# A change to a kernel

A Trainium2 kernel in raw Bass. Each change is traced through the code before it is run; then its result is given, and at the end why.

## The inputs

The reference program's inputs, by name, type and shape:

~~~text
L0_attn_x: float32 [8, 512, 256]
L0_attn_w_kv_down: float32 [256, 64]
L0_attn_w_kv_up_k: float32 [64, 256]
L0_attn_w_kv_up_v: float32 [64, 256]
L0_attn_w_q_down: float32 [256, 128]
L0_attn_w_q_up: float32 [128, 256]
L0_attn_w_k_rope: float32 [256, 16]
L0_attn_w_q_rope: float32 [256, 16]
L0_attn_w_out: float32 [256, 256]
L0_ffn_W1: float32 [1024, 256]
L0_ffn_W2: float32 [256, 1024]
L0_ffn_W3: float32 [1024, 256]
L0_c: float32 [8, 256]
L0_wmod: float32 [256, 1536]
~~~

## The kernel

This version passes the check below. Parts that the changes do not touch are left out, as marked.

~~~python
import concourse.bass as bass
from concourse import mybir
from contextlib import ExitStack
def adaln_block(nc, x_in, first_in, wmod, wq_in, wb_in, w1t, w3t, w2t, trig_in, hada_in, out):
    f32 = mybir.dt.float32
    f32r = mybir.dt.float32r
    ALU = mybir.AluOpType
    ACT = mybir.ActivationFunctionType
    AX = mybir.AxisListType
    P = 128
    B, S, D = x_in.shape
    TT = S // P
    DT = D // P
    HD = trig_in.shape[0] // 4
# ... lines 15 to 18 left out
    J = 4
# ... lines 20 to 22 left out
    PART = 2 * HD
# ... lines 24 to 32 left out
    MAXB, SCB, PVB, MISC = 0, 3, 6, 7
    GB, UB, OB = 0, 2, 4
    ctx = ExitStack()
    sem = lambda name: ctx.enter_context(nc.semaphore(name))
    sb = lambda name, shape, dt=f32: ctx.enter_context(nc.sbuf_tensor(name, shape, dt))
    flat = lambda t: t.rearrange("p a s -> p (a s)")
    with ctx:
        ps = ctx.enter_context(nc.psum_tensor("ps", [P, 8, 512], f32))
# ... lines 41 to 44 left out
        mod_t = sb("mod_t", [P, B, 8])
# ... lines 46 to 51 left out
        h_raw = sb("h_raw", [P, DT, S])
        h_hi, h_lo = sb("h_hi", [P, DT, S], f32r), sb("h_lo", [P, DT, S], f32r)
# ... lines 54 to 56 left out
        rope_c, rope_s = trig, sb("rope_s", [PART, S])
        r_hi, r_lo = sb("r_hi", [PART, S], f32r), sb("r_lo", [PART, S], f32r)
# ... lines 59 to 70 left out
        wkr_hi, wkr_lo = sb("wkr_hi", [P, DT, P], f32r), sb("wkr_lo", [P, DT, P], f32r)
        wq_hi, wq_lo = sb("wq_hi", [P, DT, D], f32r), sb("wq_lo", [P, DT, D], f32r)
        wb_hi, wb_lo = sb("wb_hi", [P, 4, D], f32r), sb("wb_lo", [P, 4, D], f32r)
        hada = wkr_raw[:, 0:P]
        y_gated = h_raw[:, :, :].rearrange("p a (t d) -> p (a t) d", d=D)
        y_last = attn[:, :, :].rearrange("p a (t d) -> p (a t) d", d=D)
        gate_sign, gate_row = inv[0:B, 0, :], inv[0:B, 1, :]
        def layer(*tensors):
            with ExitStack() as region:
                return [region.enter_context(nc.sbuf_tensor(*tensor)) for tensor in tensors]
# ... lines 81 to 84 left out
            ("w2_raw", [P, HT, D], f32), ("w2_mix", [P, HT, D], f32),
            ("w3_hi", [P, DT, HID], f32r), ("w3_lo", [P, DT, HID], f32r),
            ("w1_hi", [P, DT, HID], f32r), ("w1_lo", [P, DT, HID], f32r),
            ("w2_hi", [P, HT, D], f32r), ("w2_lo", [P, HT, D], f32r), ("hid_hi", [P, HT, S], f32r),
            ("w1_raw", [P, DT, HID], f32), ("w3_raw", [P, DT, HID], f32),
            ("silu_sb", [P, 2, S], f32), ("hid", [P, 2, S], f32))
        _, wmod_sb, wq_raw, wb_raw, _, hid_lo = layer(
            ("places_0_to_2", [P, (NG - 1) * J * 2 * S], f32), ("wmod_sb", [P, DT, 6 * D + 2 * D], f32),
            ("wq_raw", [P, 2 * D], f32), ("wb_raw", [P, 4 * D], f32), ("rest_of_probs", [P, 2 * J * S - 6 * D], f32),
            ("hid_lo", [P, HT, S], f32r))
        first_in_sb, wmod_a, wmod_b, wq_in_sb, wb_in_sb, trig_in_sb = (
            sem(n) for n in ("first_in_sb", "wmod_a", "wmod_b", "wq_in_sb", "wb_in_sb", "trig_in_sb"))
        x_first, x_second, x_rest, hada_sb = (sem(n) for n in ("x_first", "x_second", "x_rest", "hada_sb"))
        silu_c = sem("silu_c")
        mod_psum, mod_sb = sem("mod_psum"), sem("mod_sb")
# ... lines 100 to 105 stand in the diff
        max_full, max_free = sem("max_full"), sem("max_free")
        sc_full, exp_done = sem("sc_full"), sem("exp_done")
        pv_done, pv_copied, pv_parted = sem("pv_done"), sem("pv_copied"), sem("pv_parted")
        misc_full, tail_full = sem("misc_full"), sem("tail_full")
        kv_hi_done, kv_lo_done = sem("kv_hi_done"), sem("kv_lo_done")
        rope_mul, rope_added = sem("rope_mul"), sem("rope_added")
        rhi_done, rlo_done, rope_staged = sem("rhi_done"), sem("rlo_done"), sem("rope_staged")
        rope_copied = [sem(f"rope_copied{g}") for g in range(NG)]
        rope_half = sem("rope_half")
        hi_done, lo_done = sem("hi_done"), sem("lo_done")
        v_evac, v_ready = sem("v_evac"), sem("v_ready")
        stack_loaded = [sem(f"stack_loaded{g}") for g in range(NG)]
        neg_ready, max_loaded = sem("neg_ready"), sem("max_loaded")
        recip_done, norm_done = sem("recip_done"), sem("norm_done")
        inv_sent, inv_loaded = sem("inv_sent"), sem("inv_loaded")
        attn_hi_done, attn_lo_done = sem("attn_hi_done"), sem("attn_lo_done")
        gate_loaded, y_gated_done, x1_done = sem("gate_loaded"), sem("y_gated_done"), sem("x1_done")
        w_loaded = [sem(f"w_loaded{i}") for i in range(3)]
        w1_split, w3_split, w2_split = sem("w1_split"), sem("w3_split"), sem("w2_split")
        w1_hi_done, w3_hi_done, w2_hi_done = sem("w1_hi_done"), sem("w3_hi_done"), sem("w2_hi_done")
        fw_scaled, fw_stage = sem("fw_scaled"), sem("fw_stage")
        gate_full, up_full, silu_done, hid_done = (sem(n) for n in ("gate_full", "up_full", "silu_done", "hid_done"))
        hid_hi_done, hid_lo_done = sem("hid_hi_done"), sem("hid_lo_done")
        t_full = sem("t_full")
        out_full, out_free, res_done, stored = (sem(n) for n in ("out_full", "out_free", "res_done", "stored"))
        ROPE_PARTS = ((r_hi, r_hi), (r_hi, r_lo), (r_lo, r_hi))
        TASKS = [
            (0, "hT0", "ln"), (1, "hT1", "ln"), (2, "maxT1", "cur"), (3, "kvrope", "nxt"),
            (4, "q0", "nxt"), (5, "k0", "nxt"), (6, "maxT2", "cur"), (7, "v0", "nxt"), (7, "fw0", "ffn"),
            (8, "q1", "nxt"), (8, "fw1", "ffn"), (9, "k1", "nxt"), (9, "fw2", "ffn"), (10, "maxT3", "cur"),
            (11, "out0", "prev"), (12, "out1", "prev"), (13, "v1", "nxt"), (13, "fw3", "ffn"),
            (14, "maxT0", "nxt"),
        ]
        FIRST, SECOND = ("ln", "nxt"), ("cur", "ln", "nxt")
        MIDDLE, LAST = ("prev", "cur", "ln", "nxt"), ("prev", "cur", "ln", "ffn")
# ... lines 141 to 147 stand in the diff
                self.b, self.kinds = b, kinds
                self.prev, self.cur, self.nxt, self.ffn = (k in kinds for k in ("prev", "cur", "nxt", "ffn"))
                self.normalised = normalised or (b + 2, 0)
                self.tasks = [t for t in TASKS if t[2] in kinds]
            def bank(self, name):
                return FIRST_BANKS[name][0] if self.kinds == FIRST else MISC
            def at(self, step):
                return [t[1] for t in self.tasks if t[0] == step]
            def used(self, name):
                uses = lambda kinds: sum(t[2] in kinds for t in TASKS)
                here = [t[1] for t in self.tasks].index(name)
                if self.kinds == FIRST:
                    return here
                if self.kinds == SECOND:
                    return uses(FIRST) + here
                return self.b * uses(MIDDLE) + (uses(FIRST) + uses(SECOND) - uses(MIDDLE) + here)
        def bank_read(name, n):
            if name == "kvrope":
                return [(kv_lo_done, n + 1), (rope_mul, 2 * n + 2)]
# ... lines 167 to 169 left out
            if name[0] in "qk":
                return [(lo_done, 4 * n + (2 * i + (name[0] == "k") + 1))]
            kind, each = {"hT": (h_ready, DT), "v": (v_evac, 2), "out": (y_gated_done, 2), "maxT": (neg_ready, NG)}[name[:-1]]
            return [(kind, each * n + i + 1)]
        def task_before(k, name):
# ... lines 175 to 179 left out
            if k.kinds == FIRST:
                return None
            kinds = {SECOND: FIRST, MIDDLE: SECOND, LAST: MIDDLE}[k.kinds]
            before = [t for t in TASKS if t[2] in kinds][-1]
            return before[1], sequence[before[2]] - 1
        def on(engine, body):
            body(Body(-1, FIRST))
# ... lines 187 to 206 left out
        def wait(engine, semaphore, value):
            if not isinstance(value, int) or value > 0:
                engine.wait_ge(semaphore, value)
# ... lines 210 to 214 left out
        def terms_of(a, b):
            return ((a[0], b[0]), (a[1], b[0]), (a[0], b[1]))
# ... lines 217 to 226 left out
        def _(sp):
# ... lines 228 to 232 left out
            sp.dma_start(wb_raw[:, :], wb_in).then_inc(wb_in_sb, 16)
# ... lines 234 to 241 left out
            def stage_rope(n, sides):
                wait(sp, rlo_done, n + 1)
                wait(sp, rope_copied[NG - 1], n)
                for part, sources in enumerate(ROPE_PARTS):
                    for a in sides:
                        move(rope_rows[HD * part:HD * (part + 1), a, :], sources[a][a * HD:(a + 1) * HD, :], rope_staged)
            def load_stack(n, g, before, which=(0, 1, 2)):
                if before:
                    wait(sp, sc_full, TILES * (n - 1) + J * TT * (g + 1))
                wait(sp, lo_done, 2 * (2 * n + (g // 2 + 1)))
# ... lines 252 to 274 left out
            def body(k):
# ... lines 276 to 296 left out
                if k.kinds == FIRST:
# ... lines 298 to 313 left out
                if k.kinds == FIRST:
# ... lines 315 to 319 left out
                    sp.wait_ge(w_lo_done, 1)
# ... lines 321 to 338 left out
        def _(pe):
            def modulation(bank, chunks):
                for i, chunk in enumerate(chunks):
                    for t in range(DT):
                        col = chunk * D + t * P
                        for kt in range(DT):
                            last = nc.tensor.matmul(ps[:, bank, (i * DT + t) * B:(i * DT + t + 1) * B],
                                                    wmod_sb[:, kt, col:col + P], silu_ct[:, kt, :],
                                                    start=kt == 0, stop=kt == DT - 1)
                last.then_inc(mod_psum, 1)
            def warm_up(times):
                for _ in range(times):
                    nc.tensor.matmul(ps[:, MAXB, 0:first.shape[1]], ident, first[:, :], start=True, stop=True)
            def keep_warm(times):
                for _ in range(times):
                    nc.tensor.matmul(ps[:, PVB, :], wkr_hi[:, 0, :], h_hi[:, 0, :], start=True, stop=True)
            pe.wait_ge(first_in_sb, 16)
            warm_up(4)
            pe.wait_ge(silu_c, 1)
            pe.wait_ge(wmod_a, 16)
            modulation(MISC, (0, 1))
            def query_weights():
                pe.wait_ge(wq_in_sb, 16)
                for t in range(DT):
                    last = nc.tensor.matmul(ps[:, PVB, t * D:(t + 1) * D], wq_raw[:, t * P:(t + 1) * P],
                                            wq_raw[:, D:2 * D], start=True, stop=True)
                last.then_inc(wq_psum, 1)
            def later_modulation():
                pe.wait_ge(wmod_b, 16)
                modulation(SCB + 1, (3, 4))
            def raw_gates():
                pe.wait_ge(wmod_b, 16)
                pe.wait_ge(h_ready, 2)
                for i, chunk in enumerate((2, 5)):
                    for kt in range(DT):
                        last = nc.tensor.matmul(ps[0:B, SCB + 1, i * D:(i + 1) * D], silu_ct[:, kt, :],
                                                wmod_sb[:, kt, chunk * D:(chunk + 1) * D],
                                                start=kt == 0, stop=kt == DT - 1)
                last.then_inc(gate_psum, 1)
            def product(dst, pairs, n_terms, start=True):
                for i, (a, b) in enumerate(pairs):
                    last = nc.tensor.matmul(dst, a, b, start=start and i == 0, stop=i == n_terms - 1)
                return last
            def transposed(bank, n):
                for t in range(TT):
                    last = nc.tensor.transpose(ps[:, bank, t * P:(t + 1) * P], xn[:, t, n * P:(n + 1) * P], ident)
                return last
            def project_out(bank, n):
                for i in range(2):
                    tokens = slice((2 * n + i) * P, (2 * n + i + 1) * P)
                    pairs = [(a[:, kt, tokens], w[:, 2 + kt, :])
                             for a, w in terms_of((attn_hi, attn_lo), (wb_hi, wb_lo)) for kt in range(DT)]
                    last = product(ps[:, bank, i * D:(i + 1) * D], pairs, len(pairs))
                return last
            def prob_v(b, s):
                pg, pt = divmod(s, TT)
                wait(pe, exp_done, TILES * b + J * (s + 1))
                if pt == 0:
                    wait(pe, v_ready, NG * b + pg + 1)
                    wait(pe, pv_copied, NG * b + pg)
                for j in range(J):
                    last = nc.tensor.matmul(ps[2 * HD * j:2 * HD * (j + 1), PVB, :],
                                            v_ones[:, pt, J * pg + j, :, :].rearrange("p d o -> p (d o)"),
                                            probs[:, s % 2, j, :], start=pt == 0, stop=pt == TT - 1)
                last.then_inc(pv_done, 1)
            def task(k, name):
                bank = k.bank(name)
                for semaphore, count in FIRST_BANKS[name][1] if k.kinds == FIRST else bank_read(*task_before(k, name)):
                    wait(pe, semaphore, count)
                n = int(name[-1]) if name[-1].isdigit() else 0
                if name[:2] == "hT":
                    wait(pe, xn_done, 2 * (k.b + 2))
# ... lines 411 to 419 stand in the diff
                    last = product(ps[:, bank, :], pairs, len(pairs))
                elif name[0] == "k":
                    wait(pe, kv_lo_done, k.b + 2)
                    cols = slice(n * P, (n + 1) * P)
                    last = product(ps[:, bank, :], [(wb_hi[:, 0, cols], kv[:, :]), (wb_lo[:, 0, cols], kv[:, :])], 2)
                elif name[0] == "v":
                    for i in range(2):
                        tokens = slice((2 * n + i) * P, (2 * n + i + 1) * P)
                        last = product(ps[:, bank, i * D:(i + 1) * D],
                                       [(kv[:, tokens], wb_hi[:, 1, :]), (kv[:, tokens], wb_lo[:, 1, :])], 2)
                elif name[:4] == "maxT":
                    nb = k.b + 1 if n == 0 else k.b
                    wait(pe, max_free, TILES * nb + J * TT * (n + 1))
                    for t in range(TT):
                        last = nc.tensor.transpose(ps[0:J, bank, t * P:(t + 1) * P], maxima[n % 2][:, t, :], ident)
                elif name[:2] == "fw":
                    pe.wait_ge(hada_sb, 16)
                    pe.wait_ge(w_loaded[2], 16)
                    last = nc.tensor.matmul(ps[:, bank, :], hada[:, :], w2_raw[:, :, :].rearrange("p t d -> p (t d)")[:, n * S:(n + 1) * S],
                                            start=True, stop=True)
                else:
                    wait(pe, attn_lo_done, DT * k.b)
                    last = project_out(bank, n)
                last.then_inc(misc_full, 1)
            def body(k):
                if k.kinds == SECOND:
                    pe.wait_ge(ones_set, 16 * NG)
                    pe.wait_ge(consts, 2)
                    pe.wait_ge(mod_sb, 4)
                    pe.wait_ge(v_evac, 2)
                    pe.wait_ge(lo_done, 4)
                for s in range(STEPS):
                    g, kt = divmod(s, TT)
# ... lines 453 to 467 stand in the diff
                        pe.wait_ge(gate_sb, 1)
                        later_modulation()
                        pe.wait_ge(lo_done, 4)
                        keep_warm(6)
                    def max_tile(j):
                        n, mg, qt = ahead
                        if qt == 0 and j == 0:
                            wait(pe, stack_loaded[mg], LOADED * (n + 1))
                            wait(pe, rope_copied[mg], n + 1)
                        if k.kinds == FIRST and (mg, qt, j) == (0, 0, J // 2):
                            pe.wait_ge(rope_half, 1)
                        at = J * (TT * mg + qt) + j
                        tile = TILES * n + at
                        wait(pe, max_free, tile + (1 - max_ago[at]))
                        nc.tensor.matmul(ps[:, MAXB + max_turn[at], :], stack[mg][0:MROW, j, 0, qt * P:(qt + 1) * P],
                                         stack[mg][0:MROW, j, 1, :], start=True, stop=True).then_inc(max_full, 1)
                    def score_tile(j):
# ... lines 485 to 488 left out
                        nc.tensor.matmul(ps[:, SCB + sc_turn[at], :], stack[g][0:MROW + 1, j, 1, kt * P:(kt + 1) * P],
                                         stack[g][0:MROW + 1, j, 0, :], start=True, stop=True).then_inc(sc_full, 1)
                    for j, tile in ((0, max_tile), (0, score_tile), (1, max_tile), (1, score_tile), (2, max_tile),
# ... lines 492 to 501 left out
                        if tile is max_tile and ahead and k.kinds == FIRST:
                            keep_warm(1)
            on(pe, body)
            def body2(b, nxt):
                n = b + B
                wait(pe, h_hi_done, DT * (n + 1))
                wait(pe, h_lo_done, DT * (n + 1))
                first_body = isinstance(b, int) and b == 0
                for m in range(HT):
                    cols = slice(m * P, (m + 1) * P)
                    for bank, full, read, (w_hi, w_lo), split in (
# ... lines 513 to 517 left out
                        pairs = [(w[:, kt, cols], h[:, kt, :])
                                 for w, h in terms_of((w_hi, w_lo), (h_hi, h_lo)) for kt in range(DT)]
                        product(ps[:, bank + m % 2, :], pairs, len(pairs)).then_inc(full, 1)
                        if first_body and m == 0 and bank == GB:
                            prob_v(B - 1, STEPS - 1)
                    if first_body and m == TAIL_OUT_AT:
# ... lines 524 to 527 left out
                        for i, bank in enumerate((MISC, PVB)):
# ... lines 529 to 536 left out
                    pe.wait_ge(w2_split, DT)
                wait(pe, h_ready, DT * (n + 2) if nxt else DT * (n + 1))
                wait(pe, out_free, TT * b)
                for m in range(HT):
                    wait(pe, hid_hi_done, HT * b + m + 1)
                    wait(pe, hid_lo_done, HT * b + m + 1)
                    for t in range(TT):
                        rows = slice(t * P, (t + 1) * P)
                        for i, (h, w) in enumerate(terms_of((hid_hi, hid_lo), (w2_hi, w2_lo))):
                            last = nc.tensor.matmul(ps[:, OB + t, 0:D], h[:, m, rows], w[:, m, :],
                                                    start=m == 0 and i == 0, stop=m == HT - 1 and i == 2)
                        if m == HT - 1:
                            last.then_inc(out_full, 1)
            on2(pe, body2)
        @block.scalar
        def _(act):
# ... lines 553 to 560 stand in the diff
            def h_hi_part(n, i):
                wait(act, h_ready, DT * n + i + 1)
                nc.scalar.copy(h_hi[:, i, :], h_raw[:, i, :]).then_inc(h_hi_done, 1)
            def copy_pv(n, g):
                wait(act, pv_done, STEPS * n + TT * (g + 1))
                wait(act, pv_parted, 32 * (NG * n + g))
                nc.scalar.copy(pv_sb[:, :], ps[:, PVB, :]).then_inc(pv_copied, 1)
            def attn_hi_part(n, i):
                wait(act, norm_done, DT * n + i + 1)
                wait(act, y_gated_done, 2 * n)
                nc.scalar.copy(attn_hi[:, i, :], attn[:, i, :]).then_inc(attn_hi_done, 1)
            def body(k):
                for s in range(STEPS):
                    if k.kinds == FIRST and s == 3:
# ... lines 575 to 580 stand in the diff
                                                sources[1][HD:2 * HD, :].bitcast(f32)).then_inc(rope_staged, 16)
                        act.wait_ge(lo_done, 2)
                        for side in range(2):
                            to, source = content_part(0, 1, side)
                            nc.scalar.dma_start(to.bitcast(f32), source.bitcast(f32)).then_inc(stack_loaded[0], 16)
                    if k.kinds == FIRST and s == 10:
                        act.wait_ge(rope_staged, STAGED)
                        nc.scalar.copy(stack[0][0:3 * HD, J // 2:J, :, :],
                                       rope_rows.bitcast(f32).rearrange("p (o a) s -> p o a s", o=1)
                                       .to_broadcast([3 * HD, J // 2, 2, S])).then_inc(rope_half, 1)
                    for j in range(J):
                        if s % TT == 0 and j == J - 1:
                            if s == 0 and k.prev:
# ... lines 594 to 600 stand in the diff
                        if (s, j) == (6, 2) and k.prev:
                            attn_hi_part(k.b - 1, 1)
                        if (s, j) == (15, 2) and k.ffn:
                            attn_hi_part(k.b, 0)
                        if j == J // 2:
                            for name in k.at(s):
                                read_task(k, name)
                        if k.cur:
                            exponentials(k, s, j)
            def exponentials(k, s, j):
                wait(act, sc_full, TILES * k.b + J * s + j + 1)
                if j == 0:
                    wait(act, pv_done, STEPS * k.b + s - 1)
                nc.scalar.activation(probs[:, s % 2, j, :], ps[:, SCB + sc_turn[J * s + j], :], ACT.Exp, scale=SCALE).then_inc(exp_done, 1)
            def read_task(k, name):
                bank = k.bank(name)
                n = int(name[-1]) if name[-1].isdigit() else 0
                if name[:2] == "hT":
                    if n == 0:
                        wait(act, x1_done, 2 * (k.b - 1))
                        wait(act, h_lo_done, DT * (k.b + 1))
                        wait(act, lo_done, 4 * (k.b + 1))
# ... lines 623 to 628 stand in the diff
                    wait(act, misc_full, k.used(name) + 1)
                    nc.scalar.copy(kv[0:LAT, :], ps[0:LAT, bank, :]).then_inc(kv_hi_done, 1)
                elif name[0] in "qk":
                    wait(act, stack_loaded[2 * n + 1], LOADED * (k.b + 1))
                    wait(act, misc_full, k.used(name) + 1)
                    nc.scalar.copy(parts[:, n, Q_HI if name[0] == "q" else K_HI, :], ps[:, bank, :]).then_inc(hi_done, 1)
                elif name[0] == "v":
                    wait(act, v_ready, NG * (k.b + 1))
                    wait(act, misc_full, k.used(name) + 1)
                    nc.scalar.copy(v_new[:, 2 * n:2 * n + 2, :], ps[:, bank, :].rearrange("p (t d) -> p t d", t=2)).then_inc(v_evac, 1)
                elif name[:4] == "maxT":
                    nb = k.b + 1 if n == 0 else k.b
                    wait(act, max_loaded, 16 * (NG * nb + n))
                    wait(act, misc_full, k.used(name) + 1)
                    nc.scalar.activation(neg_max[:, :], ps[0:J, bank, :], ACT.Copy, scale=-1.0).then_inc(neg_ready, 1)
                    wait(act, neg_ready, NG * nb + n + 1)
                    nc.scalar.dma_start(max_row(n).bitcast(f32), neg_max[:, :].bitcast(f32)).then_inc(max_loaded, 16)
                elif name[:2] == "fw":
                    wait(act, misc_full, k.used(name) + 1)
                    nc.scalar.activation(w2_mix[:, :, :].rearrange("p t d -> p (t d)")[:, n * S:(n + 1) * S],
                                         ps[:, bank, :], ACT.Copy, scale=float(HID ** -0.5)).then_inc(fw_scaled, 1)
            on(act, body)
            copy_pv(B - 1, NG - 1)
            def body2(b, nxt):
                first_body = isinstance(b, int) and b == 0
                for m in range(HT + 1):
                    if m < HT:
                        wait(act, gate_full, HT * b + m + 1)
                        wait(act, hid_done, HT * b + m - 1)
                        nc.scalar.activation(silu_sb[:, m % 2, :], ps[:, GB + m % 2, :], ACT.Silu).then_inc(silu_done, 1)
                    if m >= 1:
                        wait(act, hid_done, HT * b + m)
                        nc.scalar.copy(hid_hi[:, m - 1, :], hid[:, (m - 1) % 2, :]).then_inc(hid_hi_done, 1)
                    if first_body and m == 4:
                        attn_hi_part(B - 1, 1)
                    if first_body and m in (1, 2):
                        half = slice((m - 1) * HT // 2, m * HT // 2)
                        act.wait_ge(fw_stage, 6)
                        nc.scalar.copy(w2_hi[:, half, :], w2_raw[:, half, :]).then_inc(w2_hi_done, 1)
# ... lines 668 to 683 left out
        def _(dve):
            def statistics(n, at, t):
                nc.vector.bn_stats(stats[:, t, :], x[:, at, t, :]).then_inc(stats_done, 1)
            def aggregates(n, n_mod=None):
                wait(dve, stats_done, TT * (n + 1))
                if n_mod is not None:
                    at, part = n_mod
                    nc.vector.tensor_copy(mod_now[:, :], mod_t[:, at, 4 * part:4 * part + 4]).then_inc(mod_copied, 1)
# ... lines 692 to 699 left out
            def modulation(half, bank):
                dve.wait_ge(mod_psum, half + 1)
                modp = ps[:, bank, 0:4 * B].rearrange("p (i b) -> p b i", b=B)
                for i in range(2):
                    nc.vector.tensor_scalar(mod_t[:, :, 4 * half + 2 * i:4 * half + 2 * i + 2], modp[:, :, 2 * i:2 * i + 2],
                                            float(i), None, ALU.add).then_inc(mod_sb, 1)
            dve.wait_ge(rstd_done, 1)
            for t in range(TT):
                last = nc.vector.tensor_scalar(xn[:, t, :], x[:, 0, t, :], mean_var[:, t, 0:1],
                                               rstd[:, t:t + 1], ALU.subtract, ALU.mult)
                if t % 2:
                    last.then_inc(xn_done, 1)
            modulation(0, MISC)
            def guarded_gates():
                dve.wait_ge(gate_psum, 1)
                gate_in, gate_tmp = ps[0:B, SCB + 1, :], ps[0:B, MAXB + 2, :]
                nc.vector.tensor_scalar(gate_tmp, gate_in, 0.0, 2.0, ALU.is_ge, ALU.mult).then_inc(gate_step, 1)
                dve.wait_ge(gate_step, 1)
                nc.vector.tensor_scalar(gate_sign, gate_tmp, -1.0, None, ALU.add).then_inc(gate_step, 1)
                dve.wait_ge(gate_step, 2)
                nc.vector.tensor_tensor(gate_tmp, gate_in, gate_sign, ALU.mult).then_inc(gate_step, 1)
                dve.wait_ge(gate_step, 3)
                nc.vector.scalar_tensor_tensor(out=gate_row, in0=gate_tmp, scalar=0.25, in1=gate_sign,
                                               op0=ALU.max, op1=ALU.mult).then_inc(gate_sb, 1)
            def layer_norm(n, at, part, t, modulated=False):
                if t < TT:
                    if t == 0:
                        wait(dve, h_ready, DT * n)
# ... lines 728 to 731 left out
                wait(dve, pv_parted, 32 * (NG * n + 2 * i + 2))
                nc.vector.reciprocal(sums[:, :, :], sums[:, :, :]).then_inc(recip_done, 1)
            def gate_attn(n, i, bank):
                if i == 0:
                    wait(dve, gate_loaded, 16 * (n + 1))
                ga = gate_now[:, :].rearrange("p (o d) -> p o d", o=1).to_broadcast([P, 2, D])
                nc.vector.tensor_tensor((y_last if n == B - 1 else y_gated)[:, 2 * i:2 * i + 2, :], ps[:, bank, :].rearrange("p (t d) -> p t d", t=2),
                                        ga, ALU.mult).then_inc(y_gated_done, 1)
            def butterfly(stage):
                h = 1 << stage
                src, dst = (w2_mix, w2_raw) if stage % 2 == 0 else (w2_raw, w2_mix)
                a, c = (v[:, :, :].rearrange("p (n two h) d -> p n two (h d)", two=2, h=h) for v in (src, dst))
                dve.wait_ge(*((fw_stage, 2 * stage) if stage else (fw_scaled, FW)))
                nc.vector.tensor_tensor(c[:, :, 0, :], a[:, :, 0, :], a[:, :, 1, :], ALU.add).then_inc(fw_stage, 1)
                nc.vector.tensor_tensor(c[:, :, 1, :], a[:, :, 0, :], a[:, :, 1, :], ALU.subtract).then_inc(fw_stage, 1)
# ... lines 747 to 753 stand in the diff
                    if k.kinds == FIRST and s == 10:
                        modulation(1, SCB + 1)
                    for j in range(J):
                        if j == J - 1:
                            for name in k.at(s):
                                read_task(k, name)
                        if max_at(k, s):
                            reduce_max(*max_at(k, s), j)
                        if k.nxt and (s, j) in NORMALISE_AT:
                            t = NORMALISE_AT.index((s, j))
                            if t == 0 and k.kinds == FIRST:
                                dve.wait_ge(x_second, 16)
                            if t == 0 and k.cur and k.normalised[1] == 0:
                                dve.wait_ge(x_rest, 16 * (k.b + 1))
                            layer_norm(k.b + 2, *k.normalised, t)
# ... lines 769 to 775 left out
                            dve.wait_ge(w_loaded[1], 16)
                        nc.vector.tensor_copy(w3_hi[:, s - 10, :], w3_raw[:, s - 10, :]).then_inc(w3_hi_done, 1)
                    if k.ffn and s in (14, 15):
                        butterfly(s - 14)
                    if k.ffn and s in (12, 13):
                        if s == 12:
                            dve.wait_ge(sc_full, TILES * k.b + J * TT * 3)
                            dve.wait_ge(w_loaded[0], 16)
                        nc.vector.tensor_copy(w1_hi[:, s - 12, :], w1_raw[:, s - 12, :]).then_inc(w1_hi_done, 1)
                        dve.wait_ge(w1_hi_done, s - 11)
                        nc.vector.tensor_tensor(w1_lo[:, s - 12, :], w1_raw[:, s - 12, :], w1_hi[:, s - 12, :].bitcast(f32), ALU.subtract).then_inc(w1_split, 1)
            def reduce_max(n, mg, qt, j):
                at = J * (TT * mg + qt) + j
                wait(dve, max_full, TILES * n + at + 1)
                nc.vector.tensor_reduce(out=maxima[mg % 2][:, qt, j:j + 1], in_=ps[:, MAXB + max_turn[at], :],
                                        axis=AX.X, op=ALU.max).then_inc(max_free, 1)
# ... lines 792 to 813 stand in the diff
                    if n == 0:
                        wait(dve, h_lo_done, DT * (k.b + 2))
                    gate_attn(k.b - 1, n, bank)
                elif name[0] in "qk":
                    order = 2 * n + (name[0] == "k")
                    hi, lo = (parts[:, n, i, :] for i in ((Q_HI, Q_LO) if name[0] == "q" else (K_HI, K_LO)))
                    wait(dve, stack_loaded[2 * n + 1], LOADED * (k.b + 1))
                    wait(dve, hi_done, 4 * (k.b + 1) + order + 1)
                    nc.vector.tensor_tensor(lo, ps[:, bank, :], hi.bitcast(f32), ALU.subtract).then_inc(lo_done, 1)
            on(dve, body)
            def body2(b, nxt):
                first_body = isinstance(b, int) and b == 0
                for m in range(HT + 1):
                    if first_body and m == TAIL_OUT_AT + 1:
                        for i, bank in enumerate((MISC, PVB)):
                            dve.wait_ge(tail_full, i + 1)
                            gate_attn(B - 1, i, bank)
                    if m < HT:
# ... lines 832 to 834 left out
                        nc.vector.tensor_tensor(hid[:, m % 2, :], ps[:, UB + m % 2, :], silu_sb[:, m % 2, :], ALU.mult).then_inc(hid_done, 1)
                    if m >= 1:
                        wait(dve, hid_hi_done, HT * b + m)
                        nc.vector.tensor_tensor(hid_lo[:, m - 1, :], hid[:, (m - 1) % 2, :],
                                                hid_hi[:, m - 1, :].bitcast(f32), ALU.subtract).then_inc(hid_lo_done, 1)
# ... lines 840 to 843 left out
                    if first_body and m == 4:
                        dve.wait_ge(w2_hi_done, 2)
                        half = slice(HT // 2, HT)
                        nc.vector.tensor_tensor(w2_lo[:, half, :], w2_raw[:, half, :], w2_hi[:, half, :].bitcast(f32), ALU.subtract).then_inc(w2_split, 1)
# ... lines 848 to 852 left out
                for t in range(TT):
                    wait(dve, out_full, TT * b + t + 1)
                    if t == 0:
                        wait(dve, res_done, TT * b)
                        wait(dve, gate_loaded, 16 * (B + b + 1))
                        if nxt:
                            wait(dve, h_lo_done, DT * (b + (B + 2)))
                    nc.vector.tensor_tensor(y_gated[:, t, :], ps[:, OB + t, 0:D], gate_now[:, :], ALU.mult).then_inc(out_free, 1)
            on2(dve, body2)
        @block.gpsimd
        def _(pool):
            nc.gpsimd.memset(v_ones[:, :, :, :, :], 1.0).then_inc(consts, 1)
            pool.wait_ge(consts, 2)
            def deviation(n):
                wait(pool, aggr_done, TT * (n + 1))
                wait(pool, xn_done, 2 * n)
                nc.gpsimd.tensor_tensor(var_eps[:, :], mean_var[:, :, 1], eps_c[:, :], ALU.add).then_inc(eps_added, 1)
                wait(pool, eps_added, n + 1)
                nc.gpsimd.tensor_tensor(rstd[:, :], var_eps[:, :], half_c[:, :], ALU.pow).then_inc(rstd_done, 1)
            def normalise(n, at):
                wait(pool, rstd_done, n + 1)
                for i in range(2):
                    tiles = slice(2 * i, 2 * i + 2)
                    nc.gpsimd.tensor_tensor(xn[:, tiles, :], x[:, at, tiles, :],
                                            mean_var[:, tiles, 0:1].to_broadcast([P, 2, D]), ALU.subtract).then_inc(centred, 1)
                    wait(pool, centred, 2 * (n - 1) + (i + 1))
                    nc.gpsimd.tensor_tensor(xn[:, tiles, :], xn[:, tiles, :],
                                            rstd[:, tiles].rearrange("p (t o) -> p t o", o=1).to_broadcast([P, 2, D]), ALU.mult).then_inc(xn_done, 1)
            def h_lo_parts(n):
                for i in range(DT):
                    wait(pool, h_hi_done, DT * n + i + 1)
                    nc.gpsimd.tensor_tensor(h_lo[:, i, :], h_raw[:, i, :], h_hi[:, i, :].bitcast(f32), ALU.subtract).then_inc(h_lo_done, 1)
            def normalise_attn(n, i):
                wait(pool, inv_loaded, 16 * (DT * n + i + 1))
                nc.gpsimd.tensor_tensor(attn[:, i, :], attn[:, i, :], inv[:, i, :], ALU.mult).then_inc(norm_done, 1)
            def attn_lo_part(n, i):
                wait(pool, attn_hi_done, DT * n + i + 1)
                wait(pool, y_gated_done, 2 * n)
                nc.gpsimd.tensor_tensor(attn_lo[:, i, :], attn[:, i, :], attn_hi[:, i, :].bitcast(f32), ALU.subtract).then_inc(attn_lo_done, 1)
            def add_attention(n, i):
                wait(pool, y_gated_done, 2 * n + i + 1)
                here = x[:, n, 2 * i:2 * i + 2, :]
                nc.gpsimd.tensor_tensor(here, here, (y_last if n == B - 1 else y_gated)[:, 2 * i:2 * i + 2, :], ALU.add).then_inc(x1_done, 1)
            def copy_rope(n, g, before, heads=J):
                wait(pool, rope_staged, STAGED * (n + 1))
                if before:
                    wait(pool, sc_full, TILES * (n - 1) + J * TT * (g + 1))
                nc.gpsimd.tensor_copy(stack[g][0:3 * HD, 0:heads, :, :],
                                      rope_rows.bitcast(f32).rearrange("p (o a) s -> p o a s", o=1).to_broadcast([3 * HD, heads, 2, S])).then_inc(rope_copied[g], 1)
            def weights_lo(i, lo, raw, hi):
                pool.wait_ge(w_hi_done, i + 1)
# ... lines 904 to 909 stand in the diff
                    wait(pool, pv_done, STEPS * (n - 1) + TT * (g + 1))
                new = v_new[:, :, J * HD * g:J * HD * (g + 1)].rearrange("p t (j d) -> p t j d", j=J)
                place = v_ones[:, :, J * g:J * (g + 1), :, :]
                nc.gpsimd.tensor_tensor(place[:, :, :, :, 0], new, place[:, :, :, :, 1], ALU.mult).then_inc(v_ready, 1)
            def body(k):
# ... lines 915 to 925 stand in the diff
                    turned = rope_c[0:PART, :]
                    nc.gpsimd.tensor_tensor(r_hi[:, :], turned, rope_s[:, :], ALU.add).then_inc(rhi_done, 1)
                    wait(pool, rhi_done, k.b + 2)
                    nc.gpsimd.tensor_tensor(turned, turned, rope_s[:, :], ALU.add).then_inc(rope_added, 1)
                    wait(pool, rope_added, k.b + 2)
                    nc.gpsimd.tensor_tensor(r_lo[:, :], turned, r_hi[:, :].bitcast(f32), ALU.subtract).then_inc(rlo_done, 1)
                if k.kinds == FIRST:
                    copy_rope(0, 0, False, J // 2)
                    copy_rope(0, 1, False)
                    pool.wait_ge(ones_set, 16 * NG)
                if k.prev:
                    normalise_attn(k.b - 1, 1)
                    attn_lo_part(k.b - 1, 1)
                if k.cur and k.nxt:
                    for g in range(2):
# ... lines 941 to 944 left out
                if k.ffn:
                    for i in range(DT):
                        pool.wait_ge(w3_hi_done, i + 1)
                        nc.gpsimd.tensor_tensor(w3_lo[:, i, :], w3_raw[:, i, :], w3_hi[:, i, :].bitcast(f32), ALU.subtract).then_inc(w3_split, 1)
# ... lines 949 to 960 left out
            def body2(b, nxt):
# ... lines 962 to 966 left out
                if first_body:
# ... lines 968 to 971 left out
                    nc.gpsimd.tensor_tensor(w2_lo[:, half, :], w2_raw[:, half, :], w2_hi[:, half, :].bitcast(f32), ALU.subtract).then_inc(w2_split, 1)
                    for i in range(2):
                        add_attention(B - 1, i)
                if nxt:
                    wait(pool, up_full, HT * b + HT)
                    h_lo_parts(n)
                for t in range(TT):
                    wait(pool, out_free, TT * b + t + 1)
                    here = x[:, b, t, :]
                    nc.gpsimd.tensor_tensor(here, here, y_gated[:, t, :], ALU.add).then_inc(res_done, 1)
            on2(pool, body2)
def kernel(**inputs):
# ... lines 984 to 987 left out
    S, HD = arr["L0_attn_x"].shape[1], arr["L0_attn_w_k_rope"].shape[1]
# ... lines 989 to 999 left out
    J = 4
# ... lines 1001 to 1026 left out
~~~

## The check

Each version is built for the chip and then run in the instruction-level simulator with its race detector on. The run must end, and the outputs must be finite and agree with the reference within bounds. A version can fail by a data race, a semaphore race, a deadlock, NaN or inf, wrong values, a read of memory that it has not written, or a refusal by the build. The simulator fills memory that was never written with NaN and refuses most reads of bytes that still belong to an earlier tile.

## Change 1, to the kernel above

~~~diff
--- before.py
+++ after.py
@@ -100,6 +100,7 @@
         wq_psum, w_hi_done, w_lo_done, wq_lo_done = (sem(n) for n in ("wq_psum", "w_hi_done", "w_lo_done", "wq_lo_done"))
         gate_psum, gate_step, gate_sb, gates_sent = (sem(n) for n in ("gate_psum", "gate_step", "gate_sb", "gates_sent"))
         consts, ones_set = sem("consts"), sem("ones_set")
+        wb_hi_done, wb_lo_done = sem("wb_hi_done"), sem("wb_lo_done")
         stats_done, aggr_done, eps_added, rstd_done = (sem(n) for n in ("stats_done", "aggr_done", "eps_added", "rstd_done"))
         centred, xn_done, mod_copied = sem("centred"), sem("xn_done"), sem("mod_copied")
         h_ready, h_hi_done, h_lo_done = sem("h_ready"), sem("h_hi_done"), sem("h_lo_done")
@@ -141,7 +142,7 @@
         FIRST_BANKS = {
             "hT0": (SCB, []), "hT1": (SCB + 1, []), "kvrope": (SCB + 2, []), "q0": (MISC, [(mod_sb, 2)]),
             "k0": (SCB, [(h_ready, 1)]), "v0": (MISC, [(lo_done, 1)]), "q1": (SCB + 2, [(kv_lo_done, 1), (rope_mul, 2)]),
-            "k1": (PVB, [(w_hi_done, 3), (wq_lo_done, 1)]), "v1": (SCB, [(lo_done, 2)]), "maxT0": (MISC, [(v_evac, 1)]),
+            "k1": (PVB, [(w_hi_done, 2), (wq_lo_done, 1)]), "v1": (SCB, [(lo_done, 2)]), "maxT0": (MISC, [(v_evac, 1)]),
         }
         class Body:
             def __init__(self, b, kinds, normalised=None):
@@ -411,9 +412,11 @@
                     last = transposed(bank, n)
                 elif name == "kvrope":
                     wait(pe, h_hi_done, DT * (k.b + 2))
+                    pairs = [(w[:, t, :], h[:, t, :]) for w, h in terms_of((wkr_hi, wkr_lo), (h_hi, h_lo)) for t in range(DT)]
+                    product(ps[:, bank, :], pairs[0:2 * DT], len(pairs))
                     wait(pe, h_lo_done, DT * (k.b + 2))
-                    pairs = [(w[:, t, :], h[:, t, :]) for w, h in terms_of((wkr_hi, wkr_lo), (h_hi, h_lo)) for t in range(DT)]
-                    last = product(ps[:, bank, :], pairs, len(pairs))
+                    for i, (w, h) in enumerate(pairs[2 * DT:]):
+                        last = nc.tensor.matmul(ps[:, bank, :], w, h, start=False, stop=i == DT - 1)
                 elif name[0] == "q":
                     pairs = [(w[:, t, n * P:(n + 1) * P], h[:, t, :])
                              for w, h in terms_of((wq_hi, wq_lo), (h_hi, h_lo)) for t in range(DT)]
@@ -453,15 +456,13 @@
                     ahead = max_at(k, s)
                     if k.kinds == FIRST and s == 2:
                         query_weights()
-                        warm_up(2)
                     if k.kinds == FIRST and s == 3:
                         pe.wait_ge(w_hi_done, 1)
                         pe.wait_ge(w_lo_done, 1)
                     if k.kinds == FIRST and s == 4:
                         pe.wait_ge(wq_lo_done, 1)
                     if k.kinds == FIRST and s == 5:
-                        pe.wait_ge(w_hi_done, 2)
-                        pe.wait_ge(w_lo_done, 2)
+                        pe.wait_ge(wb_lo_done, 1)
                     if k.kinds == FIRST and s == 6:
                         raw_gates()
                     if k.kinds == FIRST and s == 10:
@@ -553,8 +554,6 @@
             act.wait_ge(first_in_sb, 16)
             nc.scalar.activation(silu_ct[:, :, :].rearrange("p t b -> p (t b)"), ct, ACT.Silu).then_inc(silu_c, 1)
             nc.scalar.copy(flat(wkr_hi[:, :, :]), wkr_raw).then_inc(w_hi_done, 1)
-            act.wait_ge(wb_in_sb, 16)
-            nc.scalar.copy(flat(wb_hi[:, :, :]), wb_raw[:, :]).then_inc(w_hi_done, 1)
             def modulate(i, bank, columns):
                 nc.scalar.activation(h_raw[:, i, :], ps[:, bank, :], ACT.Identity,
                                      scale=columns[:, 2 + i:3 + i], bias=columns[:, i:i + 1]).then_inc(h_ready, 1)
@@ -575,6 +574,8 @@
                         act.wait_ge(wq_psum, 1)
                         nc.scalar.copy(flat(wq_hi[:, :, :]), ps[:, PVB, :]).then_inc(w_hi_done, 1)
                     if k.kinds == FIRST and s == 6:
+                        act.wait_ge(rope_added, 1)
+                        nc.scalar.copy(r_hi[:, :], rope_c[0:PART, :]).then_inc(rhi_done, 1)
                         act.wait_ge(rlo_done, 1)
                         for part, sources in enumerate(ROPE_PARTS):
                             nc.scalar.dma_start(rope_rows[HD * part:HD * (part + 1), 1, :].bitcast(f32),
@@ -594,7 +595,7 @@
                                 copy_pv(k.b - 1, NG - 1)
                             elif s and k.cur:
                                 copy_pv(k.b, s // TT - 1)
-                        if s in (1, 2) and j == 0:
+                        if s in (1, 2) and j == 0 and k.kinds != FIRST:
                             h_hi_part(k.b + 1, s - 1)
                         if (s, j) == (3, 0) and k.prev:
                             attn_hi_part(k.b - 1, 0)
@@ -623,6 +624,10 @@
                     wait(act, misc_full, k.used(name) + 1)
                     part = 1 if k.ffn else 0
                     wait(act, mod_sb, 2 * (part + 1))
+                    if k.kinds == FIRST:
+                        nc.scalar.activation(h_hi[:, n, :], ps[:, bank, :], ACT.Identity,
+                                             scale=mod_t[:, 0, 2 + n:3 + n], bias=mod_t[:, 0, n:n + 1]).then_inc(h_hi_done, 1)
+                        return
                     modulate(n, bank, mod_t[:, 0 if k.ffn else k.b + 1, 4 * part:4 * part + 4])
                 elif name == "kvrope":
                     wait(act, v_evac, 2 * (k.b + 1))
@@ -747,7 +752,7 @@
             def body(k):
                 for s in range(STEPS):
                     if k.kinds == FIRST and s == 3:
-                        dve.wait_ge(w_hi_done, 3)
+                        dve.wait_ge(w_hi_done, 2)
                         nc.vector.tensor_tensor(flat(wq_lo[:, :, :]), ps[:, PVB, :], flat(wq_hi[:, :, :]).bitcast(f32), ALU.subtract).then_inc(wq_lo_done, 1)
                     if k.kinds == FIRST and s == 6:
                         guarded_gates()
@@ -792,22 +797,30 @@
             def read_task(k, name):
                 bank = k.bank(name)
                 n = int(name[-1]) if name[-1].isdigit() else 0
-                if name == "kvrope":
+                if name[:2] == "hT" and k.kinds == FIRST:
+                    dve.wait_ge(mod_sb, 2)
+                    wait(dve, misc_full, k.used(name) + 1)
+                    nc.vector.tensor_scalar(h_raw[:, n, :], ps[:, bank, :], mod_t[:, 0, 2 + n:3 + n], mod_t[:, 0, n:n + 1],
+                                            ALU.mult, ALU.add).then_inc(h_ready, 1)
+                    for i in range(DT if n else 0):
+                        dve.wait_ge(h_ready, i + 1)
+                        dve.wait_ge(h_hi_done, i + 1)
+                        nc.vector.tensor_tensor(h_lo[:, i, :], h_raw[:, i, :], h_hi[:, i, :].bitcast(f32), ALU.subtract).then_inc(h_lo_done, 1)
+                elif name == "kvrope":
                     wait(dve, rlo_done, k.b + 1)
                     wait(dve, misc_full, k.used(name) + 1)
                     if k.kinds == FIRST:
                         dve.wait_ge(trig_in_sb, 16)
                     nc.vector.tensor_tensor(rope_c[0:PART, :], ps[LAT:LAT + PART, bank, :], trig[LAT:LAT + PART, :], ALU.mult).then_inc(rope_mul, 1)
                     nc.vector.tensor_tensor(rope_s[:, :], ps[LAT + PART:P, bank, :], trig[LAT + PART:P, :], ALU.mult).then_inc(rope_mul, 1)
+                    if k.kinds == FIRST:
+                        turned = rope_c[0:PART, :]
+                        dve.wait_ge(rope_mul, 2)
+                        nc.vector.tensor_tensor(turned, turned, rope_s[:, :], ALU.add).then_inc(rope_added, 1)
                     wait(dve, kv_hi_done, k.b + 2)
                     nc.vector.tensor_tensor(kv[LAT:P, :], ps[0:LAT, bank, :], kv[0:LAT, :].bitcast(f32), ALU.subtract).then_inc(kv_lo_done, 1)
                     if k.kinds == FIRST:
-                        turned = rope_c[0:PART, :]
-                        dve.wait_ge(rope_mul, 2)
-                        nc.vector.tensor_tensor(r_hi[:, :], turned, rope_s[:, :], ALU.add).then_inc(rhi_done, 1)
                         dve.wait_ge(rhi_done, 1)
-                        nc.vector.tensor_tensor(turned, turned, rope_s[:, :], ALU.add).then_inc(rope_added, 1)
-                        dve.wait_ge(rope_added, 1)
                         nc.vector.tensor_tensor(r_lo[:, :], turned, r_hi[:, :].bitcast(f32), ALU.subtract).then_inc(rlo_done, 1)
                 elif name[:3] == "out":
                     wait(dve, misc_full, k.used(name) + 1)
@@ -904,6 +917,10 @@
                 nc.gpsimd.tensor_tensor(flat(lo[:, :, :]), raw, flat(hi[:, :, :]).bitcast(f32), ALU.subtract).then_inc(w_lo_done, 1)
             weights_lo(0, wkr_lo, wkr_raw, wkr_hi)
             deviation(0)
+            pool.wait_ge(wb_in_sb, 16)
+            nc.gpsimd.tensor_copy(flat(wb_hi[:, :, :]), wb_raw[:, :]).then_inc(wb_hi_done, 1)
+            pool.wait_ge(wb_hi_done, 1)
+            nc.gpsimd.tensor_tensor(flat(wb_lo[:, :, :]), wb_raw[:, :], flat(wb_hi[:, :, :]).bitcast(f32), ALU.subtract).then_inc(wb_lo_done, 1)
             def copy_v(n, g, waits):
                 wait(pool, v_evac, 2 * (n + 1))
                 if waits:
@@ -915,11 +932,10 @@
                 if k.cur:
                     copy_v(k.b, NG - 1, k.prev)
                     copy_rope(k.b, NG - 1, k.prev)
-                h_lo_parts(k.b + 1)
+                if k.kinds != FIRST:
+                    h_lo_parts(k.b + 1)
                 if k.prev:
                     attn_lo_part(k.b - 1, 0)
-                if k.kinds == FIRST:
-                    weights_lo(1, wb_lo, wb_raw[:, :], wb_hi)
                 if k.cur and k.nxt:
                     wait(pool, rope_staged, STAGED * (k.b + 1))
                     wait(pool, rope_mul, 2 * (k.b + 2))
~~~

### Trace

1. The hunks in order, without judgement.
- Semaphores `wb_hi_done` and `wb_lo_done` are added.
- `FIRST_BANKS["k1"]` waits for `w_hi_done` 2 instead of 3.
- PE `kvrope`: the six-term product is split around the `h_lo_done` wait.
- PE steps 2 and 5: `warm_up(2)` is dropped; `w_hi_done` 2 and `w_lo_done` 2 become `wb_lo_done` 1.
- ACT start: the `wb_in_sb` wait and the `wb_hi` copy go.
- ACT step 6 gains a `rope_added` wait and the copy into `r_hi`.
- ACT `h_hi_part` is skipped in FIRST; ACT `hT` in FIRST writes `h_hi` from PSUM.
- DVE step 3 waits for `w_hi_done` 2.
- DVE `read_task`: `hT` in FIRST writes `h_raw` and `h_lo`; the rope order changes.
- Pool makes `wb_hi` and `wb_lo` early; `h_lo_parts` in FIRST and `weights_lo(1, ...)` go.

2. `w_hi_done` count. ACT now increments it for `wkr_hi` (1) and `wq_hi` (2). Pool's `weights_lo(0)` waits for 1, DVE at step 3 for 2, and k1 for 2. The value 3 is no longer requested on a printed line. `w_lo_done` reaches 1 only; the printed waits, SP's and PE's at step 3, ask for 1. The counts agree.

3. Who writes `wb_hi` and `wb_lo` before PE reads them? Pool waits for `wb_in_sb` 16, copies, waits for `wb_hi_done` 1, subtracts, and increments `wb_lo_done`. A wait or an explicit drain is needed between the copy and the subtraction, and the wait is present. PE at step 5 executes `pe.wait_ge(wb_lo_done, 1)` before k0, the first task using `wb_hi`; v0 follows at 7. All operands are in SBUF, so Pool may access them. The output is f32r from an f32 source; Pool already writes f32r outputs such as `r_hi` and `h_lo`. The Trainium skill does not say how f32r rounding differs between engines, and nothing printed suggests a difference.

4. Could `probs` overwrite `wb_raw` under Pool's new reads? From the `layer` list, `wb_raw` lies in the range beside `rest_of_probs`. The first `exponentials` come in SECOND after `sc_full`, from PE score tiles issued after PE met `wb_lo_done`. That chain also covers the incoming DMA, since Pool waited for `wb_in_sb`. It is ordered.

5. PE `kvrope`, with DT = 2 (`hT0` and `hT1`). `pairs` holds (wkr_hi,h_hi)x2, (wkr_lo,h_hi)x2, (wkr_hi,h_lo)x2. `product` gets the first four with `n_terms` 6: start on i=0 and no stop. The last two use `start=False`, with stop on i=1. The sum and term order match the old one. No PE matmul comes between, so no other start clears the bank's bits. The first four read `h_hi` only, covered by the `h_hi_done` wait. `last` is the final matmul and increments `misc_full`.

6. FIRST `hT` on ACT: k.b = -1, so the old columns were `mod_t[:, 0, 0:4]`, scale at 2+n and bias at n. The new operands are identical. ACT waits for `misc_full` 1 or 2 and `mod_sb` 2. DVE waits for the same and computes mult then add with `[P,1]` scalars. A separately rounded `h_raw` may differ from ACT's fused value in the last bit, but `h_lo = h_raw - h_hi` absorbs it.

7. DVE's `h_lo` loop: `range(DT if n else 0)` runs nothing for n=0 and i=0,1 for n=1. Each trip waits for `h_ready` i+1, its own earlier increment, and `h_hi_done` i+1, from ACT at steps 0 and 1. ACT needs nothing from DVE beyond `mod_sb` there, so no cycle arises.

8. Semaphores with changed producers. `h_ready` 1,2 come from DVE, 3 onwards from ACT. ACT's SECOND hT0 waits for `h_lo_done` DT*1 = 2, which DVE raises after `h_ready` 2. `h_lo_done` 3 comes from Pool after `h_hi_done` 3, which follows ACT's wait. `rhi_done` 1 is ACT's; Pool's 2 comes after `rope_staged`, which follows `rlo_done` 1 and hence DVE's wait for `rhi_done` 1. No wait can be met by the wrong increment.

9. Does `layer_norm`'s `wait(dve, h_ready, DT * n)` now stall DVE on itself? For FIRST n = 1, so it needs 2, made by DVE at (1,3). The positions of `NORMALISE_AT` are left out, so whether its first entry follows (1,3) cannot be established here. The verdict does not lean on it.

10. Reuse of banks. k0 writes SCB after `h_ready` 1, now only DVE's read. ACT's read is covered because PE waited for `h_hi_done` 2 in `kvrope` at step 3. `raw_gates` in SCB+1 waits for `h_ready` 2 and has the same earlier wait. q1 in SCB+2 waits for `kv_lo_done` 1, which follows `kv_hi_done`. k1 in PVB waits for both readers, `w_hi_done` 2 and `wq_lo_done` 1.

11. Rope. DVE: two products, wait `rope_mul` 2, add in place, `rope_added` 1, then `kv_lo`, then wait `rhi_done` 1. ACT at step 6 waits for `rope_added` 1, copies to `r_hi`, increments `rhi_done`. The removed `dve.wait_ge(rope_added, 1)` is covered: `rhi_done` 1 follows ACT's wait. Can ACT fail to reach step 6 while DVE stands in step 3? ACT needs q0 and k0 products. q0 needs `wq_lo_done`, made at the top of DVE step 3; k0 needs `kv_lo_done` 1, before DVE's wait, and Pool's `wb_lo_done`. ACT's `hi_done` copies do not wait for `lo_done`. No deadlock follows.

12. Staging: ACT's DMAs follow `rlo_done` 1, and SP's `stage_rope` waits for it too; both imply `r_hi` is complete. Rewriting `rope_c` by DVE in SECOND follows DVE's own wait for `rhi_done`, so ACT's read is finished.

13. Reads of one PSUM bank by two engines. In hT0 and hT1 of FIRST, ACT reads `ps[:, bank, :]` and DVE reads the same 128 partitions after the same `misc_full`, with nothing between. The Trainium skill's PSUM page says ScalarE-read with VectorE-read on one bank × quadrant raises `PSUM_COLLISION` on silicon. The old kvrope pair overlaps in a bank but in different quadrants (ACT `0:LAT`, DVE from `LAT`), so it proves nothing for this case. The two reads cannot corrupt each other as an ordinary read/write race; whether the detector counts read with read is not shown. This is a real hazard for the chip and the main risk here.

14. Weighing. No deadlock, wrong count, missing writer or changed arithmetic follows from the printed lines. The riskiest access is the double read of SCB and SCB+1; later overwrites are closed by PE's `h_hi_done` wait together with `h_ready`. If the detector treats simultaneous reads as a bank conflict, failure would be B. A detector of conflicting writes would pass it. The forecast is a pass, with B as the alternative.

Verdict before the run: it passes the check (chance of passing: 66 in 100).

### Result

The version failed with a data race.

~~~text
PsumBankConflict: PSUM bank conflict (core 0): Activation READ(ps) and the earlier DVE READ(ps) both use PSUM bank 3, partitions 0-31, and nothing orders them: the earlier instruction is DVE instruction #17 and engine Activation is only synchronized with DVE instructions through #16.
Prior Instruction I-7125 : DVE TensorScalarPtr wait:S[misc_full]>=1 out=[dt.float32@h_raw_set:[[1024, 128], [1, 512]]] in=[dt.float32@ps_set+1536:[[4096, 128], [1, 512]], dt.float32@mod_t_set+2:[[64, 128], [1, 1]], dt.float32@mod_t_set:[[64, 128], [1, 1]]] op0=AluOpType.mult reverse0=False op1=AluOpType.add reverse1=False apply_transpose=False is_tensor_scalar_addr=False is_scalar_tensor_tensor=False is_tensor_tensor_scan=False negate_second_output=False  update:S[h_ready]++1
Current Instruction I-5174 : ACT Activation wait:S[mod_sb]>=2 out=[dt.float32r@h_hi_set:[[1024, 128], [1, 512]]] in=[dt.float32@ps_set+1536:[[4096, 128], [1, 512]], dt.float32@mod_t_set:[[64, 128], [1, 1]], dt.float32@mod_t_set+2:[[64, 128], [1, 1]], 0] func=ActivationFunctionType.Identity  update:S[h_hi_done]++1
~~~

## Trying a fix

Step 13 of the trace found this fault. Bank 3 is `SCB`, which `hT0` uses in FIRST; Activation knows DVE only through #16, and the read is #17. `hT1` has the same unordered pair in `SCB + 1`. Making DVE wait keeps `h_hi` early for PE.

~~~diff
--- before.py
+++ after.py
@@ -800,4 +800,5 @@
                 if name[:2] == "hT" and k.kinds == FIRST:
                     dve.wait_ge(mod_sb, 2)
+                    dve.wait_ge(h_hi_done, n + 1)
                     wait(dve, misc_full, k.used(name) + 1)
                     nc.vector.tensor_scalar(h_raw[:, n, :], ps[:, bank, :], mod_t[:, 0, 2 + n:3 + n], mod_t[:, 0, n:n + 1],
~~~

`h_hi_done` n + 1 is raised by the Activation read of the same bank, so DVE's read follows it for both tiles. Activation needs only `misc_full` and `mod_sb` 2 there, both available without DVE's new wait, so no cycle arises. No count changes, and `h_ready` now covers both readers for `k0` and `raw_gates`. The remaining risk is a fault behind the first, in the new rope order or at left-out lines. Chance of passing: 82 in 100.

The patched version passed the check.

The run confirms that waiting for `h_hi_done` n + 1 ends the conflict and that no second fault stood behind it; the patched version was not run on a chip. The patch cures the fault and gives up only the overlap of the two reads of one block. A wait for `h_ready` n + 1 in ACT would order them too, but would put the write of `h_hi` behind DVE's read. The loop's `h_hi_done` waits are now redundant.

## Why change 1 failed

The deciding rule is that two engines may not read one PSUM bank × quadrant at once: the Trainium skill's page on PSUM says that ScalarE-read with VectorE-read collides, with an error and mostly wrong data. Waiting on the same matmul result does not order its readers. Before the change only ACT read the `hT` results in their banks. Reads released together would harm a chip too.

The trace in hindsight. Step 13 found the pair and the rule, then left it open with "whether the detector counts read with read is not shown", and step 14 forecast a pass. The check's text does not name PSUM bank conflicts, but the cited page counts reads against reads as collisions, which was reason to forecast a failure; the run settled that the detector reports them too.

Step 13 also says the two reads "cannot corrupt each other as an ordinary read/write race". That comfort is empty, since the same page says that colliding readers mostly get wrong data.

Step 9 is wrong that the verdict does not lean on the left-out positions of `NORMALISE_AT`. If the first entry came before (1, 3), DVE would wait there for its own later `h_ready` increment and the run would not end. The pass of the patched version shows that this does not happen.

The printed passing code shows the discipline. For `q` and `k`, DVE does `wait(dve, hi_done, ...)` before it reads the bank that ACT copies, and in `kvrope` it waits for `kv_hi_done` before reading `ps[0:LAT, bank, :]`. Step 10 checked only later overwrites of the banks, which do not order the two readers. The patched version applies the same discipline to `hT0` and `hT1`.

To carry over. When a change makes a second engine read a PSUM result, check that a wait, or a chain of waits, orders the two reads themselves where they share a bank × quadrant: waiting on the same producer does not order them, and two reads there at the same time already collide.
